# A change to a kernel

A Trainium2 kernel in raw Bass. Each change is traced through the code before it is run; then its result is given, and at the end why.

## The inputs

From the reference program:

~~~python
kernel_name = 'mk_adj_ffn_d1_adj_r2_368e29'
~~~

The reference program's inputs, by name, type and shape:

~~~text
x: float32 [2048, 256]
adj: int32 [2048, 2048]
L0_gnn_W_self: float32 [256, 256]
L0_gnn_b_self: float32 [256]
L0_gnn_W_nb: float32 [256, 256]
L0_gnn_b_nb: float32 [256]
L0_gnn_W_comb: float32 [512, 256]
L0_gnn_b_comb: float32 [256]
L0_ffn_gate_w: float32 [256, 8]
L0_ffn_gate_b: float32 [8]
L0_ffn_w1: float32 [8, 256, 1024]
L0_ffn_b1: float32 [8, 1024]
L0_ffn_w2: float32 [8, 1024, 256]
L0_ffn_b2: float32 [8, 256]
~~~

## The kernel

This version passes the check below. Parts that the changes do not touch are left out, as marked.

~~~python
from contextlib import ExitStack
import concourse.bass as bass
from concourse import mybir
F32 = mybir.dt.float32
F16 = mybir.dt.float16
BF16 = mybir.dt.bfloat16
I32 = mybir.dt.int32
U32 = mybir.dt.uint32
ALU = mybir.AluOpType
ACT = mybir.ActivationFunctionType
AX = mybir.AxisListType.X
RADD = bass.bass_isa.ReduceOp.add
AT = bass.IndirectOffsetOnAxis
P = 128
EPS = 1e-5
TOP_EXP = 15
def wait(eng, sem, value):
    if isinstance(value, int) and value <= 0:
        return
    eng.wait_ge(sem, value)
def gnn_moe_kernel(nc, x, adj, w_self, b_self, w_nb, b_nb, w_comb, b_comb,
                   gate_w, gate_b, w1, b1, w2, b2, out):
    N, D = x.shape
    E, _, I = w1.shape
    KD = D // P
    KI = I // P
    NT = N // P
    HJ = NT // 2
    SLOT_TILES = (2 * N + E * (P - 1)) // P
    BLOCKS = N // P
    ROW = D + 2
    assert NT == 2 * E and BLOCKS * E == P and KD == 2
    hrows = nc.dram_tensor("hrows", [N, ROW], F32, kind="Internal").ap()
    idtab = nc.dram_tensor("idtab", [P, P], I32, kind="Internal").ap()
    idtab_flat = idtab.rearrange("b (s a) -> (b s) a", a=1)
    with ExitStack() as ctx:
        def sb(name, shape, dt):
            return ctx.enter_context(nc.sbuf_tensor(name, shape, dt))
        def psum(name, shape, dt):
            return ctx.enter_context(nc.psum_tensor(name, shape, dt))
        def sem(name):
            return ctx.enter_context(nc.semaphore(name))
# ... lines 43 to 45 left out
        XH = sb("XH", [P, NT, D + 2], F16)
        XL = sb("XL", [P, NT, D], F16)
        adj_rows = sb("adj_rows", [P, 2, N], BF16)
        w_stage = sb("w_stage", [P, 2, KD * I], F32)
        maskT = sb("maskT", [P, 2, NT, P], F16)
        scr1 = W1L[:, E // 2:E].rearrange("p e k i -> p (e k i)").bitcast(F32)
        scr2 = W2S[:, 3 * E // 4:E].rearrange("p e k i -> p (e k i)").bitcast(F32)
        x0 = scr2.rearrange("p (t d) -> p t d", d=D)
# ... lines 54 to 62 left out
        ws_prod = sb("ws_prod", [P, KD, D], F32)
        wn_prod = sb("wn_prod", [P, KD, D], F32)
        bias = sb("bias", [P, D], F32)
        gw = sb("gw", [P, KD, E], F32)
        gb = sb("gb", [P, E], F32)
        bT = sb("bT", [P, NB], F32)
        b1T = bT[:, 0:E * KI].rearrange("p (e c) -> p e c", e=E)
        ident_f = sb("ident_f", [P, P], F32)
        ident_b = sb("ident_b", [P, P], BF16)
        ident_h = sb("ident_h", [P, P], F16)
        before = sb("before", [P, P], BF16)
        ones_b = sb("ones_b", [P, P], BF16)
        iota_e = sb("iota_e", [P, E], F32)
        expert_base = sb("expert_base", [P, E], F32)
        iota_p = sb("iota_p", [P, 1], F32)
        iota_f = sb("iota_f", [P, P], F32)
        slot_ids = sb("slot_ids", [P, NT * 2], I32)
        zero_ids = sb("zero_ids", [P, P], I32)
        minus_half = sb("minus_half", [P, NT], F32)
        ln_stat = sb("ln_stat", [P, NT, 6], F32)
# ... lines 83 to 90 stand in the diff
        h32 = sb("h32", [P, D], F32)
        hT = sb("hT", [P, KD, P], F32)
        hrow = sb("hrow", [P, 2, ROW], F32)
        deg = sb("deg", [P, 2], F32)
        rdeg = sb("rdeg", [P, 2], F32)
# ... lines 96 to 99 left out
        lg = sb("lg", [P, E], F32)
        lmax = sb("lmax", [P, 1], F32)
        lshift = sb("lshift", [P, E], F32)
        pexp = sb("pexp", [P, E], F32)
        psum_e = sb("psum_e", [P, 1], F32)
        prec = sb("prec", [P, 1], F32)
        prob = sb("prob", [P, E], F32)
        top = sb("top", [P, 8], F32)
        top_i = sb("top_i", [P, 8], U32)
        top_f = sb("top_f", [P, 2], F32)
        vdiff = sb("vdiff", [P, 1], F32)
# ... lines 111 to 118 stand in the diff
        dest = sb("dest", [P, 2], F32)
        dest_i = sb("dest_i", [P, 2, 2], I32)
        ssq = sb("ssq", [P, 2], F32)
        fro_now = sb("fro_now", [P, 2], F32)
        fro = sb("fro", [P, 2 * E], F32)
        half_exp = sb("half_exp", [P, 2 * E], I32)
        w_scale = sb("w_scale", [P, 2 * E], I32)
        w_inv = sb("w_inv", [P, 2 * E], I32)
# ... lines 127 to 129 left out
        h_half = sb("h_half", [P, E], I32)
        h_scale = sb("h_scale", [P, E], I32)
        h_inv = sb("h_inv", [P, E], I32)
# ... lines 133 to 156 left out
        ids_now = sb("ids_now", [P, 2, 2], I32)
        src_now = sb("src_now", [P, 2], I32)
        dst_now = sb("dst_now", [P, 2], I32)
        tile_choice = sb("tile_choice", [P, SLOT_TILES], F32)
        tile_expert = sb("tile_expert", [1, SLOT_TILES], I32)
# ... lines 162 to 165 left out
        b2_all = adj_rows[:].rearrange("p u n -> p (u n)").bitcast(F32).rearrange("p (e d) -> p e d", e=E)
        XL_flat = XL[:].rearrange("p t d -> p (t d)")
        mt_flat = maskT[:].rearrange("p u j s -> p (u j s)")
        xg = mt_flat[:, 0:4 * ROW].bitcast(F32).rearrange("p (b d) -> p b d", b=2)
        xgT = mt_flat[:, 2080:3104].rearrange("p (b j s) -> p b j s", b=2, j=4)
        yg = XL_flat[:, 0:1024].bitcast(F32).rearrange("p (b d) -> p b d", b=2)
        y32 = XL_flat[:, 1024:1536].bitcast(F32)
        gate = sb("gate", [P, SLOT_TILES], F32)
# ... lines 174 to 184 stand in the diff
        s_wcomb = sem("s_wcomb")
        s_small = sem("s_small")
        s_const = sem("s_const")
        s_set = sem("s_set")
        s_rstd = sem("s_rstd")
        s_xn = sem("s_xn")
        s_xh = sem("s_xh")
        s_xl = sem("s_xl")
# ... lines 193 to 203 left out
        s_adj = [sem(f"s_adj{u}") for u in range(2)]
        s_w = [sem(f"s_w{u}") for u in range(2)]
        s_x = [sem(f"s_xrow{u}") for u in range(2)]
        s_x1st = [sem(f"s_x1st{u}") for u in range(2)]
        s_hst = [sem(f"s_hst{u}") for u in range(2)]
        s_idst = [sem(f"s_idst{u}") for u in range(2)]
        s_tr = [sem("s_trA"), sem("s_trB")]
        s_mask = [sem("s_maskA"), sem("s_maskB")]
# ... lines 212 to 220 stand in the diff
        s_x1 = sem("s_x1")
        s_ln = sem("s_ln")
        s_ve = sem("s_ve")
        s_rs = sem("s_rs")
        s_h = sem("s_h")
# ... lines 226 to 231 stand in the diff
        s_vdiff = sem("s_vdiff")
        s_ediff = sem("s_ediff")
        s_meta = sem("s_meta")
        s_chosen = sem("s_chosen")
        s_rank = sem("s_rank")
        s_dest = sem("s_dest")
        s_hlo = sem("s_hlo")
        s_hhi = sem("s_hhi")
        s_sq = sem("s_sq")
        s_fro = sem("s_fro")
        s_scl = sem("s_scl")
        s_frc = sem("s_frc")
        s_scale = sem("s_scale")
        s_whi = sem("s_whi")
# ... lines 246 to 258 left out
        s_idn = sem("s_idn")
# ... lines 260 to 279 left out
        def stage_w(u):
            return w_stage[:, u].rearrange("p (k i) -> p k i", k=KD if u == 0 else KI)
        def wsplit(u, e):
            if u == 0:
                hi, lo = W1H[:, e], W1L[:, e]
# ... lines 285 to 298 stand in the diff
        def slot_steps(eng, step, new_round=None, rounds=(SLOT_TILES - 3) // 4, end=SLOT_TILES):
            step(0, 0, 0)
            step(1, 1, 0)
            with eng.Fori(0, rounds) as q:
                if new_round:
                    new_round()
                for j in range(4):
                    step(q * 4 + (2 + j), j % 2, q * 2 + (1 + j // 2))
            if new_round:
                new_round()
            for t in range(2 + 4 * rounds, end):
                step(t, t % 2, t // 2)
# ... lines 311 to 313 left out
        def _(sp):
            for g in range(4):
                sp.dma_start(x0[:, 4 * g:4 * g + 4], x_t[4 * g:4 * g + 4].rearrange("t p d -> p t d")).then_inc(s_xin[g], 16)
# ... lines 317 to 321 left out
            sp.dma_start(bias[:], b_comb.partition_broadcast(P)).then_inc(s_small, 16)
            sp.dma_start(gw[:], gate_w.rearrange("(k p) e -> p k e", p=P)).then_inc(s_small, 16)
            sp.dma_start(gb[:], gate_b.partition_broadcast(P)).then_inc(s_small, 16)
            sp.dma_start(b_rows[0:E * KI, :], b1.rearrange("e (c p) -> (e c) p", p=P)).then_inc(s_small, 16)
            def load_w(i, u, k):
                src = w1_t if u == 0 else w2_t
                e = k
                sp.dma_start(stage_w(u), src[bass.ds(e, 1)].rearrange("a p k i -> p (a k) i")).then_inc(s_w[u], 16)
            load_w(0, 0, 0)
            load_w(1, 1, 0)
            def step(s, u, k):
                if is_step(s, 0, NT - 1):
                    wait(sp, s_h, s - 1)
                    wait(sp, s_x1st[u], 16 * k)
                    sp.dma_start(x1[:, u], x_t[bass.ds(s, 1)].rearrange("t p d -> p (t d)")).then_inc(s_x[u], 16)
                if is_step(s, 1, NT - 2):
                    wait(sp, s_wlo, s)
                    load_w(s + 1, 1 - u, k + u)
# ... lines 340 to 346 stand in the diff
            graph_steps(sp, step)
            sp.wait_ge(s_tr[1], NT)
            sp.dma_start(b2_all, b2.rearrange("e d -> (e d)").partition_broadcast(P).rearrange("p (e d) -> p e d", e=E)).then_inc(s_b2, 16)
        @block.gpsimd
        def _(pool):
            for t in (ident_f, ident_b, ident_h):
                pool.memset(t[:], 0.0).then_inc(s_gps, 1)
            pool.memset(before[:], 1.0).then_inc(s_gps, 1)
# ... lines 355 to 357 left out
            def load_adj(s, u):
                pool.dma_start(adj_rows[:, u], adj_t[bass.ds(s, 1)].rearrange("t p j -> p (t j)")).then_inc(s_adj[u], 16)
            load_adj(0, 0)
            load_adj(1, 1)
            for t in (ident_f, ident_b, ident_h):
# ... lines 363 to 366 left out
            pool.memset(ones_b[:], 1.0).then_inc(s_const, 1)
            pool.memset(XH[:, :, D:D + 2], 1.0).then_inc(s_const, 1)
            pool.memset(chosen_sum[:], 0.0).then_inc(s_const, 1)
            pool.memset(minus_half[:], -0.5).then_inc(s_const, 1)
            pool.iota(iota_e[:], pattern=[[1, E]], base=0, channel_multiplier=0, allow_small_or_imprecise_dtypes=True).then_inc(s_const, 1)
            pool.iota(expert_base[:], pattern=[[N, E]], base=0, channel_multiplier=0, allow_small_or_imprecise_dtypes=True).then_inc(s_const, 1)
            pool.iota(expert_blk[:], pattern=[[BLOCKS, E]], base=0, channel_multiplier=0, allow_small_or_imprecise_dtypes=True).then_inc(s_const, 1)
            pool.iota(iota_p[:], pattern=[[0, 1]], base=0, channel_multiplier=1, allow_small_or_imprecise_dtypes=True).then_inc(s_const, 1)
            pool.iota(iota_f[:], pattern=[[1, P]], base=0, channel_multiplier=0, allow_small_or_imprecise_dtypes=True).then_inc(s_const, 1)
            pool.iota(slot_ids[:].rearrange("p (t c) -> p t c", c=2), pattern=[[2 * P, NT], [1, 2]], base=0, channel_multiplier=2).then_inc(s_const, 1)
            pool.wait_ge(s_const, 14)
            pool.wait_ge(s_set, NT + NT + 1)
            pool.tensor_tensor(ln_rs[:], ln_ve[:], minus_half[:], ALU.pow).then_inc(s_rstd, 1)
            pool.wait_ge(s_b1q, 2)
            pool.partition_all_reduce(b1fro[:], b1q[:], P, RADD).then_inc(s_b1f, 1)
# ... lines 382 to 389 stand in the diff
                    pool.nop(nofuse=True)
                    halves = hrow[:, u, 0:D].bitcast(F16)
                    pool.tensor_copy(halves[:, 0:D], h32[:]).then_inc(s_hhi, 1)
# ... lines 393 to 408 stand in the diff
                    pool.partition_all_reduce(fro_now[:, u:u + 1], ssq[:, u:u + 1], P, RADD).then_inc(s_fro, 1)
                if is_step(s, 1, NT):
# ... lines 411 to 425 stand in the diff
            pool.wait_ge(s_blk, 1)
            pool.indirect_dma_start(out=ids[0:SLOT_TILES, :], out_offset=None, in_=idtab,
                                    in_offset=AT(ap=blk_i[0:SLOT_TILES, 0:1], axis=0)).then_inc(s_ids, 16)
            for u in range(2):
                pool.wait_ge(s_hst[u], 16 * (NT // 2))
                pool.wait_ge(s_x1st[u], 16 * (NT // 2))
            pool.wait_ge(s_table, 1)
            def gather(t, u):
                pool.tensor_copy(src_now[:, u:u + 1], tile_src[:, bass.ds(t, 1)]).then_inc(s_src, 1)
                wait(pool, s_src, t + 1)
                pool.nop(nofuse=True)
                pool.indirect_dma_start(out=xg[:, u], out_offset=None, in_=hrows,
                                        in_offset=AT(ap=src_now[:, u:u + 1], axis=0)).then_inc(s_xg[u], 16)
            def gather_next(t, u):
                wait(pool, s_wsel, t - 1)
                pool.nop(nofuse=True)
# ... lines 442 to 447 left out
            def scatter(t, u):
                pool.tensor_copy(dst_now[:, u:u + 1], tile_dst[:, bass.ds(t, 1)]).then_inc(s_dst, 1)
# ... lines 450 to 455 left out
                pool.indirect_dma_start(out=out, out_offset=AT(ap=dst_now[:, u:u + 1], axis=0),
                                        in_=yg[:, u], in_offset=None, bounds_check=N - 1, oob_is_err=False,
                                        compute_op=ALU.add).then_inc(s_add, 16)
            def step(t, u, k):
                if is_step(t, 0, SLOT_TILES - 4):
                    gather_next(t + 3, 1 - u)
                if is_step(t, 1, SLOT_TILES):
                    scatter(t - 1, 1 - u)
            slot_steps(pool, step, rounds=(SLOT_TILES - 7) // 4, end=SLOT_TILES + 1)
            pool.wait_ge(s_add, 16 * SLOT_TILES)
        @block.scalar
        def _(act):
            act.wait_ge(s_const, 6)
            for i, (src, dst) in enumerate(((bank[2], selfT), (bank[3], nbT))):
                act.wait_ge(s_setT, i + 1)
                act.activation(dst, src[:].rearrange("p (k d) -> p k d", k=KD), ACT.Copy).then_inc(s_setTc, 1)
            for i, (src, dst) in enumerate(((bank[4], ws_prod), (bank[5], wn_prod))):
                act.wait_ge(s_setP, i + 1)
                act.activation(dst[:], src[:].rearrange("p (k d) -> p k d", k=KD), ACT.Copy).then_inc(s_setPc, 1)
            for g in range(4):
                act.wait_ge(s_xn, g + 1)
# ... lines 477 to 506 stand in the diff
            act.wait_ge(s_table, 1)
            def step(t, u, k):
                e = act.value_load(tile_expert[0:1, bass.ds(t, 1)], min_val=0, max_val=E - 1)
                for half in range(2):
                    wait(act, s_mm1[half], t + 1)
                    wait(act, s_hidl[half], t)
                    for c in range(4 * half, 4 * half + 4):
                        src = bank[1 + 2 * u + half][:, (c % 4) * P:(c % 4 + 1) * P]
                        ins = act.activation(act32[:, c], src, ACT.Relu, scale=scaleA[:, bass.ds(e, 1)],
                                             bias=biasA[:, bass.ds(e, 1), c:c + 1].rearrange("p a c -> p (a c)"))
                    ins.then_inc(s_act[half], 1)
            slot_steps(act, step)
        @block.vector
        def _(dve):
            n = 0
            for g in range(4):
                dve.wait_ge(s_xin[g], 16)
                for t in range(4 * g, 4 * g + 4):
                    dve.bn_stats(ln_stat[:, t], x0[:, t]).then_inc(s_set, 1)
                    n += 1
            dve.wait_ge(s_set, n)
            for t in range(NT):
                dve.bn_aggr(ln_mv[:, t], ln_stat[:, t]).then_inc(s_set, 1)
                n += 1
            dve.wait_ge(s_set, n)
            dve.tensor_scalar(ln_ve[:], ln_mv[:, :, 1], EPS, None, ALU.add).then_inc(s_set, 1)
            n += 1
            dve.wait_ge(s_b1T, 1)
            dve.tensor_copy(bT[:], bank[7][:, 0:NB]).then_inc(s_b1q, 1)
            dve.wait_ge(s_b1q, 1)
            dve.wait_ge(s_const, 6)
# ... lines 538 to 554 stand in the diff
            n += 1
# ... lines 556 to 588 stand in the diff
                    dve.scalar_tensor_tensor(out=lo, in0=stage_w(o),
# ... lines 590 to 636 stand in the diff
                                             op0=ALU.max, op1=ALU.add).then_inc(s_x1, 1)
                    wait(dve, s_x1, c + 1)
                    dve.bn_stats(st2[:], x1[:, o]).then_inc(s_ln, 1)
                    wait(dve, s_ln, base + 1)
                    dve.nop(nofuse=True)
# ... lines 642 to 659 stand in the diff
            def link(ins):
                nonlocal n
                ins.then_inc(s_tab, 1)
                n += 1
                dve.wait_ge(s_tab, n)
            link(dve.tensor_copy(cnt[:], cnt_ps))
            link(dve.tensor_scalar(cnt_i[:], cnt[:], float(P - 1), None, ALU.add))
            link(dve.tensor_scalar(tiles_i[:], cnt_i[:], 7, None, ALU.logical_shift_right))
            link(dve.tensor_copy(ntile[:], tiles_i[:]))
            src = ntile[:]
            for i, d in enumerate((1, 2, 4)):
                link(dve.tensor_copy(pfx[:, i, 0:d], src[:, 0:d]))
                link(dve.tensor_tensor(pfx[:, i, d:E], src[:, d:E], src[:, 0:E - d], ALU.add))
                src = pfx[:, i]
            link(dve.tensor_tensor(start_t[:], src, ntile[:], ALU.subtract))
            link(dve.tensor_scalar(past[:], src, iota_p[:], None, ALU.is_le))
# ... lines 676 to 684 left out
            def plink(ins):
                nonlocal m
                ins.then_inc(s_prm, 1)
# ... lines 688 to 741 left out
            def step(t, u, k):
                for half in range(2):
                    part = slice(4 * half, 4 * half + 4)
                    wait(dve, s_act[half], t + 1)
                    wait(dve, s_mm2, t - 1)
                    dve.tensor_copy(hid_h[:, u, part], act32[:, part]).then_inc(s_hidh[half], 1)
                    wait(dve, s_hidh[half], t + 1)
                    dve.tensor_tensor(hid_l[:, u, part], act32[:, part], hid_h[:, u, part], ALU.subtract).then_inc(s_hidl[half], 1)
                    if half == 0 and is_step(t, 0, SLOT_TILES - 2):
                        rows_turned(t + 1, 1 - u)
                if not isinstance(t, int) or t >= 1:
                    rows_out(t - 1, 1 - u)
# ... lines 754 to 756 left out
        def _(pe):
            pe.wait_ge(s_const, 14)
            pe.wait_ge(s_small, 96)
            pe.transpose(bank[7][:, 0:NB], b_rows, ident_f[0:NB, 0:NB]).then_inc(s_b1T, 1)
            pe.wait_ge(s_wself, 32)
            for src, dst in ((raw_self, bank[2]), (raw_nb, bank[3])):
                for kb in range(KD):
                    for ka in range(KD):
                        at = kb * D + ka * P
                        ins = pe.transpose(dst[:, at:at + P], src[:, ka, kb * P:(kb + 1) * P], ident_f[:])
                ins.then_inc(s_setT, 1)
            pe.wait_ge(s_wcomb, 16)
            for i, (src, dst) in enumerate(((selfT, bank[4]), (nbT, bank[5]))):
                pe.wait_ge(s_setTc, i + 1)
                for ka in range(KD):
                    for kb in range(KD):
                        ins = pe.matmul(dst[:, ka * D:(ka + 1) * D], src[:, kb, ka * P:(ka + 1) * P], raw_comb[:, i * KD + kb],
                                        start=(kb == 0), stop=(kb == KD - 1))
                ins.then_inc(s_setP, 1)
            pe.wait_ge(s_bcols, 2 * KD)
            for i in range(2 * KD):
                ins = pe.matmul(bank[6][:, 0:D], bias_cols[:, i], raw_comb[:, i], start=(i == 0), stop=(i == 2 * KD - 1))
            ins.then_inc(s_setP, 1)
# ... lines 780 to 839 stand in the diff
            pe.wait_ge(s_tokf, 1)
            R = SLOT_TILES
            for i in range(3):
                pe.transpose(bank[4][:, 64 * i:64 * i + R], tok_f[0:R, i], ident_f[0:R, 0:R])
            pe.transpose(bank[4][0:1, 192:192 + R], tcol[0:R, 2:3], ident_f[0:R, 0:R]).then_inc(s_tabT, 1)
            def turn_rows(t, u, k):
                wait(pe, s_xg[u], 16 * (k + 1))
                wait(pe, s_xgc, t)
                for j in range(4):
                    ins = pe.transpose(bank[0][:, 64 * j:64 * (j + 1)].bitcast(F16), xg[:, u, j * 64:(j + 1) * 64].bitcast(F16), ident_h[:])
                ins.then_inc(s_xgT, 1)
            def expert_of(t):
                return pe.value_load(tile_expert[0:1, bass.ds(t, 1)], min_val=0, max_val=E - 1)
            def up(e, t, u, c):
# ... lines 854 to 857 left out
                dst = bank[1 + 2 * u + c // 4][:, (c % 4) * P:(c % 4 + 1) * P]
                for kd in range(KD):
                    cols = slice(c * P, (c + 1) * P)
# ... lines 861 to 865 left out
                if c % 4 == 3:
                    ins.then_inc(s_mm1[c // 4], 1)
# ... lines 868 to 885 left out
            def step(t, u, k):
                nonlocal e_last
                e_now = expert_of(t)
                if e_last is None and is_step(t, 1, SLOT_TILES):
                    e_last = expert_of(t - 1)
                for c in range(KI):
                    up(e_now, t, u, c)
                    if is_step(t, 1, SLOT_TILES):
                        down(e_last, t - 1, 1 - u, c)
                    if c == 3 and is_step(t, 0, SLOT_TILES - 2):
                        turn_rows(t + 1, 1 - u, k + u)
                e_last = e_now
# ... lines 898 to 921 left out
~~~

## The check

Each version is built for the chip and then run in the instruction-level simulator with its race detector on. The run must end, and the outputs must be finite and agree with the reference within bounds. A version can fail by a data race, a semaphore race, a deadlock, NaN or inf, wrong values, a read of memory that it has not written, or a refusal by the build. The simulator fills memory that was never written with NaN and refuses most reads of bytes that still belong to an earlier tile. The race detector takes semaphore waits and drains, with what follows from them, as order. Queue order serves between TensorE's matmuls and transposes, except in the row-tile case below; on another engine it does not order a compute instruction's write after an earlier compute instruction's read, whatever the distance. It also counts as data races, when nothing orders them, two engines on one PSUM bank and 32-partition quadrant, reads included; two matmuls from different row tiles of one tiling mode into one bank and quadrant; and two Pool instructions in which different Q7 cores both read or both write the same 16 partitions, the cores being counted from each operand's start partition. A wait on an engine's compute instruction covers its earlier compute instructions. Most reads of SBUF or PSUM bytes last written under another tensor's name are refused, padding included.

## Change 1, to the kernel above

~~~diff
--- before.py
+++ after.py
@@ -83,8 +83,7 @@
         ln_mv = sb("ln_mv", [P, NT, 2], F32)
         ln_ve = sb("ln_ve", [P, NT], F32)
         ln_rs = sb("ln_rs", [P, NT], F32)
-        x32 = sb("x32", [P, D], F32)
-        aggn = sb("aggn", [P, D], F32)
+        mean_nb = sb("mean_nb", [P, D], F32)
         cT = sb("cT", [P, 4, P], F32)
         pre = sb("pre", [P, D], F32)
         x1 = sb("x1", [P, 2, D], F32)
@@ -111,8 +110,8 @@
         ediff = sb("ediff", [P, 1], F32)
         eplus = sb("eplus", [P, 1], F32)
         gate0 = sb("gate0", [P, 1], F32)
-        pick = sb("pick", [P, 2, E], F32)
-        chosen = sb("chosen", [P, E], BF16)
+        pick = sb("pick", [P, 2, 2, E], F32)
+        chosen = sb("chosen", [P, 2, E], BF16)
         chosen_sum = sb("chosen_sum", [P, E], BF16)
         place = sb("place", [P, E], F32)
         pjunk = sb("pjunk", [P, 2, E], F32)
@@ -174,11 +173,11 @@
         bank = [psum(f"bank{i}", [P, 512], F32) for i in range(8)]
         mask_ps = [bank[i][:].bitcast(BF16).rearrange("p (j s) -> p j s", s=P) for i in range(2)]
         agg_ps = [bank[2], bank[3]]
-        trx_ps = bank[4][:].rearrange("p (k s) -> p k s", s=P)
-        pre_ps = bank[5][:, 0:D]
+        deg_ps = bank[4][:, 0:1]
+        pre_ps = bank[5]
         hT_ps = bank[6][:, 0:D].rearrange("p (k s) -> p k s", s=P)
         lg_ps = bank[7][:, 0:E]
-        rank_ps = bank[7][:, 16:16 + E]
+        rank_ps = bank[4][:, 16:16 + E]
         cnt_ps = bank[7][:, 32:32 + E]
         s_xin = [sem(f"s_xin{g}") for g in range(4)]
         s_wself = sem("s_wself")
@@ -212,9 +211,7 @@
         s_agg = sem("s_agg")
         s_deg = sem("s_deg")
         s_rdeg = sem("s_rdeg")
-        s_aggn = sem("s_aggn")
-        s_x32 = sem("s_x32")
-        s_ct = sem("s_ct")
+        s_nb = sem("s_nb")
         s_ctc = sem("s_ctc")
         s_pre = sem("s_pre")
         s_prec = sem("s_prec")
@@ -226,6 +223,8 @@
         s_ht = sem("s_ht")
         s_htc = sem("s_htc")
         s_lg = sem("s_lg")
+        s_lgc = sem("s_lgc")
+        s_slot = sem("s_slot")
         s_gate = sem("s_gate")
         s_shift = sem("s_shift")
         s_pexp = sem("s_pexp")
@@ -285,14 +284,16 @@
             else:
                 hi, lo = W2S[:, e, :, 0:D], W2S[:, e, :, D:2 * D]
             return hi.rearrange("p a k i -> p (a k) i"), lo.rearrange("p a k i -> p (a k) i")
-        LAST = NT + 1
+        ROUTE_LAST = NT + 1
+        RANK_LAST = NT + 2
+        LAST = NT + 3
         def graph_steps(eng, step):
-            for s in range(4):
+            for s in range(6):
                 step(s, s % 2, s // 2)
-            with eng.Fori(0, NT // 2 - 3) as q:
+            with eng.Fori(0, NT // 2 - 5) as q:
                 for u in range(2):
-                    step(q * 2 + (4 + u), u, q + 2)
-            for s in range(NT - 2, NT + 2):
+                    step(q * 2 + (6 + u), u, q + 3)
+            for s in range(NT - 4, LAST + 1):
                 step(s, s % 2, s // 2)
         def is_step(s, lo, hi):
             return not isinstance(s, int) or lo <= s <= hi
@@ -340,7 +341,7 @@
                 if is_step(s, 1, NT):
                     wait(sp, s_x1, s)
                     sp.dma_start(out_t[bass.ds(s - 1, 1)].rearrange("t p d -> p (t d)"), x1[:, 1 - u]).then_inc(s_x1st[1 - u], 16)
-                if is_step(s, 2, LAST):
+                if is_step(s, 2, ROUTE_LAST):
                     wait(sp, s_hlo, s - 1)
                     wait(sp, s_meta, s - 1)
                     sp.dma_start(hrows_t[bass.ds(s - 2, 1)].rearrange("t p d -> p (t d)"), hrow[:, u]).then_inc(s_hst[u], 16)
@@ -382,8 +383,19 @@
             pool.wait_ge(s_xl, 4)
             pool.wait_ge(s_xh, 4)
             pool.wait_ge(s_idz, 16)
+            pool.wait_ge(s_tr[1], 1)
+            load_adj(2, 0)
             def step(s, u, k):
-                if is_step(s, 2, LAST):
+                if is_step(s, 4, LAST):
+                    wait(pool, s_dest, s - 3)
+                    pool.nop(nofuse=True)
+                    pool.tensor_copy(ids_now[:, u], slot_ids[:, bass.ds((s - 4) * 2, 2)]).then_inc(s_idn, 1)
+                    wait(pool, s_idn, s - 3)
+                    pool.nop(nofuse=True)
+                    for c in range(2):
+                        pool.indirect_dma_start(out=idtab_flat, out_offset=AT(ap=dest_i[:, u, c:c + 1], axis=0),
+                                                in_=ids_now[:, u, c:c + 1], in_offset=None).then_inc(s_idst[u], 16)
+                if is_step(s, 2, ROUTE_LAST):
                     wait(pool, s_hst[u], 16 * (k - 1))
                     pool.nop(nofuse=True)
                     wait(pool, s_h, s - 1)
@@ -393,16 +405,10 @@
                     wait(pool, s_hhi, s - 1)
                     pool.nop(nofuse=True)
                     pool.tensor_tensor(halves[:, D:2 * D], h32[:], halves[:, 0:D], ALU.subtract).then_inc(s_hlo, 1)
-                if is_step(s, 0, NT - 1):
-                    wait(pool, s_ct, s)
+                if is_step(s, 0, NT - 4):
+                    wait(pool, s_tr[1], s + 2)
                     pool.nop(nofuse=True)
-                    src_h = XH[:, bass.ds(s, 1), 0:D].rearrange("p a d -> p (a d)")
-                    src_l = XL[:, bass.ds(s, 1), :].rearrange("p a d -> p (a d)")
-                    pool.tensor_tensor(x32[:], src_h, src_l, ALU.add).then_inc(s_x32, 1)
-                if is_step(s, 0, NT - 3):
-                    wait(pool, s_tr[1], s + 1)
-                    pool.nop(nofuse=True)
-                    load_adj(s + 2, u)
+                    load_adj(s + 3, 1 - u)
                 if is_step(s, 0, NT - 1):
                     wait(pool, s_sq, s + 1)
                     pool.nop(nofuse=True)
@@ -411,15 +417,6 @@
                     wait(pool, s_ve, s)
                     pool.nop(nofuse=True)
                     pool.tensor_tensor(rs2[:, 1 - u:2 - u], ve2[:, 1 - u:2 - u], minus_half[:, 0:1], ALU.pow).then_inc(s_rs, 1)
-                if is_step(s, 2, LAST):
-                    wait(pool, s_dest, s - 1)
-                    pool.nop(nofuse=True)
-                    pool.tensor_copy(ids_now[:, u], slot_ids[:, bass.ds((s - 2) * 2, 2)]).then_inc(s_idn, 1)
-                    wait(pool, s_idn, s - 1)
-                    pool.nop(nofuse=True)
-                    for c in range(2):
-                        pool.indirect_dma_start(out=idtab_flat, out_offset=AT(ap=dest_i[:, u, c:c + 1], axis=0),
-                                                in_=ids_now[:, u, c:c + 1], in_offset=None).then_inc(s_idst[u], 16)
             graph_steps(pool, step)
             for u in range(2):
                 pool.wait_ge(s_idst[u], 32 * (NT // 2))
@@ -477,30 +474,32 @@
                 act.activation(XH[:, 4 * g:4 * g + 4, 0:D], x0[:, 4 * g:4 * g + 4], ACT.Copy).then_inc(s_xh, 1)
             def step(s, u, k):
                 if is_step(s, 1, NT):
-                    wait(act, s_rdeg, s)
-                    wait(act, s_ct, s - 1)
-                    act.activation(aggn[:], agg_ps[1 - u][:, 0:D], ACT.Copy, scale=rdeg[:, 1 - u:2 - u]).then_inc(s_aggn, 1)
-                    wait(act, s_ct, s)
+                    wait(act, s_agg, s)
                     wait(act, s_pre, s - 1)
-                    act.activation(cT[:], trx_ps, ACT.Copy).then_inc(s_ctc, 1)
-                if is_step(s, 2, LAST):
+                    act.activation(cT[:], agg_ps[1 - u][:].rearrange("p (k s) -> p k s", s=P), ACT.Copy).then_inc(s_ctc, 1)
+                    hi, _ = wsplit(1 - u, bass.ds(k if u else k - 1, 1))
+                    wait(act, s_scale, s)
+                    act.activation(hi, stage_w(1 - u), ACT.Copy,
+                                   scale=w_scale[:, bass.ds(s - 1, 1)].bitcast(F32)).then_inc(s_whi, 1)
+                if is_step(s, 0, NT - 1):
+                    junk, _ = wsplit(u, bass.ds(k, 1))
+                    wait(act, s_w[u], 16 * (k + 1))
+                    wait(act, s_frc, s - 1)
+                    act.activation(junk, stage_w(u), ACT.Square, accum_out=ssq[:, u:u + 1]).then_inc(s_sq, 1)
+                if is_step(s, 2, ROUTE_LAST):
                     wait(act, s_ht, s - 1)
                     wait(act, s_lg, s - 2)
                     act.activation(hT[:], hT_ps, ACT.Copy).then_inc(s_htc, 1)
-                if is_step(s, 0, NT - 1):
-                    hi, _ = wsplit(u, bass.ds(k, 1))
-                    wait(act, s_w[u], 16 * (k + 1))
-                    wait(act, s_fro, s - 1)
-                    act.activation(hi, stage_w(u), ACT.Square, accum_out=ssq[:, u:u + 1]).then_inc(s_sq, 1)
-                if is_step(s, 2, LAST):
+                if is_step(s, 1, NT):
+                    wait(act, s_pre, s)
+                    wait(act, s_rdeg, s)
+                    wait(act, s_prec, s - 1)
+                    act.activation(mean_nb[:], pre_ps[:, 0:D], ACT.Copy, scale=rdeg[:, 1 - u:2 - u]).then_inc(s_nb, 1)
+                if is_step(s, 2, ROUTE_LAST):
                     wait(act, s_shift, s - 1)
                     act.activation(pexp[:], lshift[:], ACT.Exp, accum_out=psum_e[:]).then_inc(s_pexp, 1)
                     wait(act, s_vdiff, s - 1)
                     act.activation(ediff[:], vdiff[:], ACT.Exp).then_inc(s_ediff, 1)
-                if is_step(s, 0, NT - 1):
-                    wait(act, s_scale, s + 1)
-                    act.activation(hi, stage_w(u), ACT.Copy,
-                                   scale=w_scale[:, bass.ds(s, 1)].bitcast(F32)).then_inc(s_whi, 1)
             graph_steps(act, step)
             act.wait_ge(s_param, 1)
             act.wait_ge(s_wlo, NT)
@@ -538,17 +537,20 @@
             for i in range(2 * KD):
                 dve.tensor_scalar(bias_cols[:, i], ones_b[:], bT[:, E * KI + i:E * KI + i + 1], None, ALU.mult).then_inc(s_bcols, 1)
             dve.wait_ge(s_rstd, 1)
-            for g in range(4):
-                for t in range(4 * g, 4 * g + 4):
-                    ins = dve.tensor_scalar(x0[:, t], x0[:, t], ln_mv[:, t, 0:1], ln_rs[:, t:t + 1], ALU.subtract, ALU.mult)
-                    if t % 4 < 3:
-                        ins.then_inc(s_set, 1)
-                        n += 1
-                ins.then_inc(s_xn, 1)
-                dve.wait_ge(s_set, n)
-                dve.wait_ge(s_xn, g + 1)
-                dve.wait_ge(s_xh, g + 1)
-                dve.tensor_tensor(XL[:, 4 * g:4 * g + 4], x0[:, 4 * g:4 * g + 4], XH[:, 4 * g:4 * g + 4, 0:D], ALU.subtract).then_inc(s_xl, 1)
+            for g in range(5):
+                if g < 4:
+                    for t in range(4 * g, 4 * g + 4):
+                        ins = dve.tensor_scalar(x0[:, t], x0[:, t], ln_mv[:, t, 0:1], ln_rs[:, t:t + 1], ALU.subtract, ALU.mult)
+                        if t % 4 < 3:
+                            ins.then_inc(s_set, 1)
+                            n += 1
+                    ins.then_inc(s_xn, 1)
+                if g >= 1:
+                    part = slice(4 * g - 4, 4 * g)
+                    dve.wait_ge(s_set, n)
+                    dve.wait_ge(s_xn, g)
+                    dve.wait_ge(s_xh, g)
+                    dve.tensor_tensor(XL[:, part], x0[:, part], XH[:, part, 0:D], ALU.subtract).then_inc(s_xl, 1)
             dve.wait_ge(s_setP, 3)
             dve.tensor_tensor(bias[:], bank[6][:, 0:D], bias[:], ALU.add).then_inc(s_bias, 1)
             dve.tensor_tensor(b1sq, bT[:, 0:E * KI], bT[:, 0:E * KI], ALU.mult).then_inc(s_set, 1)
@@ -556,33 +558,51 @@
             dve.wait_ge(s_set, n)
             dve.tensor_reduce(b1q[:], b1sq.rearrange("p (e c) -> p e c", e=E), AX, ALU.add).then_inc(s_b1q, 1)
             dve.wait_ge(s_bias, 1)
-            GATE = 15
+            GATE = 11
+            SLOT = 3
             LN = 2
+            def mask(s, u):
+                for half in range(2):
+                    wait(dve, s_tr[half], s + 1)
+                    wait(dve, s_agg, s - 1)
+                    dve.tensor_scalar(maskT[:, u, HJ * half:HJ * (half + 1)], mask_ps[half], 0.0, None,
+                                      ALU.is_gt).then_inc(s_mask[half], 1)
+            mask(0, 0)
             def step(s, u, k):
                 o = 1 - u
                 if is_step(s, 1, NT):
-                    wait(dve, s_agg, s)
-                    dve.tensor_scalar(deg[:, o:o + 1], agg_ps[o][:, D:D + 1], 1.0, None, ALU.max).then_inc(s_deg, 1)
-                    wait(dve, s_deg, s)
-                    dve.reciprocal(rdeg[:, o:o + 1], deg[:, o:o + 1]).then_inc(s_rdeg, 1)
-                if is_step(s, 2, LAST):
+                    col = bass.ds(s - 1, 1)
+                    wait(dve, s_fro, s)
+                    dve.tensor_scalar(half_exp[:, col], fro_now[:, o:o + 1].bitcast(I32), 24, None, ALU.logical_shift_right).then_inc(s_scl, 1)
+                    wait(dve, s_scl, s)
+                    dve.tensor_scalar(w_scale[:, col], half_exp[:, col], -float(2 ** 23), float((189 + TOP_EXP) * 2 ** 23),
+                                      ALU.mult, ALU.add).then_inc(s_scale, 1)
+                    dve.tensor_copy(fro[:, col], fro_now[:, o:o + 1]).then_inc(s_frc, 1)
+                if is_step(s, 2, ROUTE_LAST):
                     wait(dve, s_rs, s - 1)
                     wait(dve, s_ht, s - 2)
                     wait(dve, s_hlo, s - 2)
                     dve.tensor_scalar(h32[:], x1[:, u], mv2[:, u, 0:1], rs2[:, u:u + 1], ALU.subtract, ALU.mult).then_inc(s_h, 1)
-                if is_step(s, 0, NT - 1):
-                    for half in range(2):
-                        wait(dve, s_tr[half], s + 1)
-                        wait(dve, s_agg, s - 1)
-                        dve.tensor_scalar(maskT[:, u, HJ * half:HJ * (half + 1)], mask_ps[half], 0.0, None,
-                                          ALU.is_gt).then_inc(s_mask[half], 1)
-                    col = bass.ds(s, 1)
-                    wait(dve, s_fro, s + 1)
-                    dve.tensor_copy(fro[:, col], fro_now[:, u:u + 1]).then_inc(s_frc, 1)
-                    dve.tensor_scalar(half_exp[:, col], fro_now[:, u:u + 1].bitcast(I32), 24, None, ALU.logical_shift_right).then_inc(s_scl, 1)
-                    wait(dve, s_scl, s + 1)
-                    dve.tensor_scalar(w_scale[:, col], half_exp[:, col], -float(2 ** 23), float((189 + TOP_EXP) * 2 ** 23),
-                                      ALU.mult, ALU.add).then_inc(s_scale, 1)
+                if is_step(s, 1, NT):
+                    wait(dve, s_agg, s)
+                    wait(dve, s_nb, s - 2)
+                    dve.tensor_scalar(deg[:, o:o + 1], deg_ps, 1.0, None, ALU.max).then_inc(s_deg, 1)
+                    wait(dve, s_deg, s)
+                    dve.reciprocal(rdeg[:, o:o + 1], deg[:, o:o + 1]).then_inc(s_rdeg, 1)
+                if is_step(s, 4, LAST):
+                    r, base = s - 4, (s - 4) * SLOT
+                    wait(dve, s_rank, r + 1)
+                    dve.tensor_tensor(place[:], rank_ps, expert_base[:], ALU.add).then_inc(s_slot, 1)
+                    dve.tensor_tensor(chosen_sum[:], chosen_sum[:], chosen[:, u], ALU.add).then_inc(s_slot, 1)
+                    wait(dve, s_slot, base + 1)
+                    for c in range(2):
+                        ins = dve.tensor_tensor_reduce(pjunk[:, c], place[:], pick[:, u, c], 1.0, 0.0, ALU.mult, ALU.add, dest[:, c:c + 1])
+                    ins.then_inc(s_slot, 1)
+                    wait(dve, s_slot, base + 3)
+                    wait(dve, s_idst[u], 32 * (k - 2))
+                    dve.tensor_copy(dest_i[:, u], dest[:]).then_inc(s_dest, 1)
+                if is_step(s, 0, NT - 2):
+                    mask(s + 1, o)
                 if is_step(s, 1, NT):
                     hi, lo = wsplit(o, bass.ds(k if u else k - 1, 1))
                     wait(dve, s_whi, s)
@@ -590,47 +610,9 @@
                                              scalar=w_scale[:, bass.ds(s - 1, 1)].bitcast(F32),
                                              in1=hi,
                                              op0=ALU.mult, op1=ALU.subtract).then_inc(s_wlo, 1)
-                if is_step(s, 2, LAST):
-                    r = s - 2
-                    base, i = r * GATE, 0
-                    wait(dve, s_lg, r + 1)
-                    dve.tensor_tensor(lg[:], lg_ps, gb[:], ALU.add).then_inc(s_gate, 1)
-                    wait(dve, s_gate, base + 1)
-                    dve.tensor_reduce(lmax[:], lg[:], AX, ALU.max).then_inc(s_gate, 1)
-                    wait(dve, s_gate, base + 2)
-                    dve.tensor_scalar(lshift[:], lg[:], lmax[:], None, ALU.subtract).then_inc(s_shift, 1)
-                    wait(dve, s_pexp, r + 1)
-                    dve.reciprocal(prec[:], psum_e[:]).then_inc(s_gate, 1)
-                    wait(dve, s_gate, base + 3)
-                    dve.tensor_scalar(prob[:], pexp[:], prec[:], None, ALU.mult).then_inc(s_gate, 1)
-                    wait(dve, s_gate, base + 4)
-                    dve.nop(nofuse=True)
-                    dve.max(top[:], prob[:]).then_inc(s_gate, 1)
-                    wait(dve, s_gate, base + 5)
-                    dve.tensor_tensor(vdiff[:], top[:, 1:2], top[:, 0:1], ALU.subtract).then_inc(s_vdiff, 1)
-                    dve.max_index(top_i[:], top[:], prob[:]).then_inc(s_gate, 1)
-                    wait(dve, s_gate, base + 6)
-                    dve.tensor_copy(top_f[:], top_i[:, 0:2]).then_inc(s_gate, 1)
-                    wait(dve, s_gate, base + 7)
-                    for c in range(2):
-                        dve.tensor_scalar(pick[:, c], iota_e[:], top_f[:, c:c + 1], None, ALU.is_equal).then_inc(s_gate, 1)
-                    wait(dve, s_gate, base + 9)
-                    wait(dve, s_rank, r)
-                    dve.tensor_tensor(chosen[:], pick[:, 0], pick[:, 1], ALU.add).then_inc(s_chosen, 1)
-                    wait(dve, s_ediff, r + 1)
-                    dve.tensor_scalar(eplus[:], ediff[:], 1.0, None, ALU.add).then_inc(s_gate, 1)
-                    wait(dve, s_gate, base + 10)
-                    dve.reciprocal(gate0[:], eplus[:]).then_inc(s_gate, 1)
-                    wait(dve, s_gate, base + 11)
-                    wait(dve, s_hst[u], 16 * (k - 1))
-                    meta = hrow[:, u, D:ROW]
-                    dve.tensor_copy(meta[:, 0:1], gate0[:]).then_inc(s_gate, 1)
-                    dve.scalar_tensor_tensor(out=meta[:, 1:2], in0=ediff[:], scalar=-1.0, in1=gate0[:],
-                                             op0=ALU.add, op1=ALU.mult).then_inc(s_meta, 1)
-                if is_step(s, 1, NT):
                     c, base = s - 1, (s - 1) * LN
-                    wait(dve, s_pre, c + 1)
-                    dve.tensor_tensor(pre[:], pre_ps, bias[:], ALU.add).then_inc(s_prec, 1)
+                    wait(dve, s_nb, c + 1)
+                    dve.tensor_tensor(pre[:], mean_nb[:], pre_ps[:, D:2 * D], ALU.add).then_inc(s_prec, 1)
                     wait(dve, s_prec, c + 1)
                     wait(dve, s_x[o], 16 * (k + u))
                     dve.scalar_tensor_tensor(out=x1[:, o], in0=pre[:], scalar=0.0, in1=x1[:, o],
@@ -642,18 +624,43 @@
                     dve.bn_aggr(mv2[:, o], st2[:]).then_inc(s_ln, 1)
                     wait(dve, s_ln, base + 2)
                     dve.tensor_scalar(ve2[:, o:o + 1], mv2[:, o, 1:2], EPS, None, ALU.add).then_inc(s_ve, 1)
-                if is_step(s, 2, LAST):
-                    r, base = s - 2, (s - 2) * GATE
-                    wait(dve, s_rank, r + 1)
-                    dve.tensor_tensor(place[:], rank_ps, expert_base[:], ALU.add).then_inc(s_gate, 1)
-                    dve.tensor_tensor(chosen_sum[:], chosen_sum[:], chosen[:], ALU.add).then_inc(s_gate, 1)
-                    wait(dve, s_gate, base + 13)
+                if is_step(s, 2, ROUTE_LAST):
+                    r = s - 2
+                    base = r * GATE
+                    wait(dve, s_lg, r + 1)
+                    dve.tensor_tensor(lg[:], lg_ps, gb[:], ALU.add).then_inc(s_lgc, 1)
+                    wait(dve, s_lgc, r + 1)
+                    dve.tensor_reduce(lmax[:], lg[:], AX, ALU.max).then_inc(s_gate, 1)
+                    wait(dve, s_gate, base + 1)
+                    dve.tensor_scalar(lshift[:], lg[:], lmax[:], None, ALU.subtract).then_inc(s_shift, 1)
+                    wait(dve, s_pexp, r + 1)
+                    dve.reciprocal(prec[:], psum_e[:]).then_inc(s_gate, 1)
+                    wait(dve, s_gate, base + 2)
+                    dve.tensor_scalar(prob[:], pexp[:], prec[:], None, ALU.mult).then_inc(s_gate, 1)
+                    wait(dve, s_gate, base + 3)
+                    dve.nop(nofuse=True)
+                    dve.max(top[:], prob[:]).then_inc(s_gate, 1)
+                    wait(dve, s_gate, base + 4)
+                    dve.tensor_tensor(vdiff[:], top[:, 1:2], top[:, 0:1], ALU.subtract).then_inc(s_vdiff, 1)
+                    dve.max_index(top_i[:], top[:], prob[:]).then_inc(s_gate, 1)
+                    wait(dve, s_gate, base + 5)
+                    dve.tensor_copy(top_f[:], top_i[:, 0:2]).then_inc(s_gate, 1)
+                    wait(dve, s_gate, base + 6)
                     for c in range(2):
-                        ins = dve.tensor_tensor_reduce(pjunk[:, c], place[:], pick[:, c], 1.0, 0.0, ALU.mult, ALU.add, dest[:, c:c + 1])
-                    ins.then_inc(s_gate, 1)
-                    wait(dve, s_gate, base + 15)
-                    wait(dve, s_idst[u], 32 * (k - 1))
-                    dve.tensor_copy(dest_i[:, u], dest[:]).then_inc(s_dest, 1)
+                        dve.tensor_scalar(pick[:, u, c], iota_e[:], top_f[:, c:c + 1], None, ALU.is_equal).then_inc(s_gate, 1)
+                    wait(dve, s_gate, base + 8)
+                    wait(dve, s_rank, r - 1)
+                    dve.tensor_tensor(chosen[:, u], pick[:, u, 0], pick[:, u, 1], ALU.add).then_inc(s_chosen, 1)
+                    wait(dve, s_ediff, r + 1)
+                    dve.tensor_scalar(eplus[:], ediff[:], 1.0, None, ALU.add).then_inc(s_gate, 1)
+                    wait(dve, s_gate, base + 9)
+                    dve.reciprocal(gate0[:], eplus[:]).then_inc(s_gate, 1)
+                    wait(dve, s_gate, base + 10)
+                    wait(dve, s_hst[u], 16 * (k - 1))
+                    meta = hrow[:, u, D:ROW]
+                    dve.tensor_copy(meta[:, 0:1], gate0[:]).then_inc(s_gate, 1)
+                    dve.scalar_tensor_tensor(out=meta[:, 1:2], in0=ediff[:], scalar=-1.0, in1=gate0[:],
+                                             op0=ALU.add, op1=ALU.mult).then_inc(s_meta, 1)
             graph_steps(dve, step)
             dve.wait_ge(s_cnt, 1)
             n = 0
@@ -780,60 +787,68 @@
             pe.wait_ge(s_setPc, 2)
             pe.wait_ge(s_bias, 1)
             pe.wait_ge(s_b1q, 1)
+            def transpose_rows(s, u, k):
+                wait(pe, s_adj[u], 16 * (k + 1))
+                for half in range(2):
+                    wait(pe, s_mask[half], s)
+                    for j in range(HJ):
+                        at = (half * HJ + j) * P
+                        ins = pe.transpose(mask_ps[half][:, j], adj_rows[:, u, at:at + P], ident_b[:])
+                    ins.then_inc(s_tr[half], 1)
             def aggregate(s, u, half):
                 for j in range(HJ * half, HJ * (half + 1)):
                     if isinstance(s, int) and s == 0 and j % 4 == 0:
                         pe.wait_ge(s_xl, j // 4 + 1)
-                    pe.matmul(agg_ps[u][:, 0:D + 1], maskT[:, u, j], XH[:, j, 0:D + 1], start=(j == 0), stop=False)
-                    ins = pe.matmul(agg_ps[u][:, 0:D], maskT[:, u, j], XL[:, j], start=False, stop=(j == NT - 1))
-                return ins
+                    for kd in range(KD):
+                        cols = slice(kd * P, (kd + 1) * P)
+                        pe.matmul(agg_ps[u][:, cols], XH[:, j, cols], maskT[:, u, j], start=(j == 0 and kd == 0), stop=False)
+                        pe.matmul(agg_ps[u][:, cols], XL[:, j, cols], maskT[:, u, j], start=False, stop=(j == NT - 1 and kd == KD - 1))
+            transpose_rows(0, 0, 0)
             def step(s, u, k):
                 if is_step(s, 0, NT - 1):
-                    wait(pe, s_adj[u], 16 * (k + 1))
-                    for half in range(2):
-                        wait(pe, s_mask[half], s)
-                        for j in range(HJ):
-                            at = (half * HJ + j) * P
-                            ins = pe.transpose(mask_ps[half][:, j], adj_rows[:, u, at:at + P], ident_b[:])
-                        ins.then_inc(s_tr[half], 1)
-                if is_step(s, 1, NT):
-                    wait(pe, s_aggn, s)
-                    wait(pe, s_x32, s)
+                    wait(pe, s_mask[0], s + 1)
                     wait(pe, s_ctc, s - 1)
-                    for i, src in enumerate((aggn, x32)):
-                        for kd in range(KD):
-                            ins = pe.transpose(trx_ps[:, i * KD + kd], src[:, kd * P:(kd + 1) * P], ident_f[:])
-                    ins.then_inc(s_ct, 1)
-                if is_step(s, 2, LAST):
+                    aggregate(s, u, 0)
+                if is_step(s, 0, NT - 2):
+                    transpose_rows(s + 1, 1 - u, k + u)
+                if is_step(s, 0, NT - 1):
+                    wait(pe, s_mask[1], s + 1)
+                    aggregate(s, u, 1)
+                    for kd in range(KD):
+                        cols = slice(kd * P, (kd + 1) * P)
+                        dst = agg_ps[u][:, D + kd * P:D + (kd + 1) * P]
+                        pe.matmul(dst, XH[:, bass.ds(s, 1), cols].rearrange("p a d -> p (a d)"), ident_h[:], start=True, stop=False)
+                        ins = pe.matmul(dst, XL[:, bass.ds(s, 1), cols].rearrange("p a d -> p (a d)"), ident_h[:], start=False, stop=True)
+                    wait(pe, s_rdeg, s)
+                    wait(pe, s_dest, s - 4)
+                    for j in range(NT):
+                        ins = pe.matmul(deg_ps, maskT[:, u, j], XH[:, j, D:D + 1], start=(j == 0), stop=(j == NT - 1))
+                    ins.then_inc(s_agg, 1)
+                if is_step(s, 3, RANK_LAST):
+                    wait(pe, s_chosen, s - 2)
+                    wait(pe, s_dest, s - 3)
+                    pe.matmul(rank_ps, before[:], chosen[:, 1 - u], start=True, stop=False)
+                    pe.matmul(rank_ps, ones_b[:], chosen_sum[:], start=False, stop=True).then_inc(s_rank, 1)
+                if is_step(s, 2, ROUTE_LAST):
                     wait(pe, s_h, s - 1)
                     wait(pe, s_htc, s - 2)
                     for kd in range(KD):
                         ins = pe.transpose(hT_ps[:, kd], h32[:, kd * P:(kd + 1) * P], ident_f[:])
                     ins.then_inc(s_ht, 1)
-                if is_step(s, 0, NT - 1):
-                    wait(pe, s_mask[0], s + 1)
-                    wait(pe, s_aggn, s - 1)
-                    aggregate(s, u, 0)
-                if is_step(s, 2, LAST):
+                if is_step(s, 1, NT):
+                    wait(pe, s_ctc, s)
+                    wait(pe, s_prec, s - 1)
+                    for kd in range(KD):
+                        pe.matmul(pre_ps[:, 0:D], cT[:, kd], wn_prod[:, kd], start=(kd == 0), stop=(kd == KD - 1))
+                    for kd in range(KD):
+                        pe.matmul(pre_ps[:, D:2 * D], cT[:, KD + kd], ws_prod[:, kd], start=(kd == 0), stop=False)
+                    pe.matmul(pre_ps[:, D:2 * D], ident_f[:], bias[:], start=False, stop=True).then_inc(s_pre, 1)
+                if is_step(s, 2, ROUTE_LAST):
                     wait(pe, s_htc, s - 1)
-                    wait(pe, s_dest, s - 2)
+                    wait(pe, s_lgc, s - 2)
                     for kd in range(KD):
                         ins = pe.matmul(lg_ps, hT[:, kd], gw[:, kd], start=(kd == 0), stop=(kd == KD - 1))
                     ins.then_inc(s_lg, 1)
-                if is_step(s, 1, NT):
-                    wait(pe, s_ctc, s)
-                    wait(pe, s_prec, s - 1)
-                    for i in range(2 * KD):
-                        prod = wn_prod if i < KD else ws_prod
-                        ins = pe.matmul(pre_ps, cT[:, i], prod[:, i % KD], start=(i == 0), stop=(i == 2 * KD - 1))
-                    ins.then_inc(s_pre, 1)
-                if is_step(s, 2, LAST):
-                    wait(pe, s_chosen, s - 1)
-                    pe.matmul(rank_ps, before[:], chosen[:], start=True, stop=False)
-                    pe.matmul(rank_ps, ones_b[:], chosen_sum[:], start=False, stop=True).then_inc(s_rank, 1)
-                if is_step(s, 0, NT - 1):
-                    wait(pe, s_mask[1], s + 1)
-                    aggregate(s, u, 1).then_inc(s_agg, 1)
             graph_steps(pe, step)
             pe.wait_ge(s_dest, NT)
             pe.matmul(cnt_ps, ones_b[:], chosen_sum[:], start=True, stop=True).then_inc(s_cnt, 1)
~~~

### Trace

1. Hunks in order.
- `x32`, `aggn` go, `mean_nb` comes; `pick`, `chosen` gain a slot index.
- `deg_ps` = bank[4][:, 0:1], `rank_ps` = bank[4][:, 16:24], `pre_ps` = all of bank 5.
- New semaphores `s_nb`, `s_lgc`, `s_slot`.
- `graph_steps` runs s = 0..19.
- SP: hrow store bounded by ROUTE_LAST.
- Pool: `load_adj(2, 0)` hoisted, id scatter lags 4, `x32` block goes.
- ACT: `cT` from `agg_ps`, scaled copy lags one step, `mean_nb` copy.
- DVE: setup loop skewed, `mask`, deg, rank and gate blocks reordered.
- PE: transposed aggregation, identity matmuls, deg, rank, pre groups.

2. Sizes. NT = 2E, BLOCKS·E = 128 give E = 8, NT = 16, D = 256, HJ = 8. The loop covers s = 6..11 (3 trips), k = q+3 = s//2. The tail is 12..19. All `is_step` ranges (widest bounds 4 and NT-4 = 12) contain 6..11, and waits such as s-4 are positive there.

3. Bank 4, deg write against DVE reads. PE step s writes `deg_ps` after `wait(pe, s_rdeg, s)` and `wait(pe, s_dest, s - 4)`. `s_rdeg` = s comes from DVE step s, covering its deg read of tile s-1. DVE step t reads `rank_ps` and raises `s_dest` to t-3. So PE step s, waiting for s-4, is ordered after the rank read of DVE step s-1. Is it ordered against the rank read of DVE step s? That read waits `s_rank` ≥ s-3, raised by PE step s-1 (step t raises it to t-2). Nothing more holds it. At s = 4: DVE step 4 runs `reciprocal(rdeg...)`, `s_rdeg` = 4, and goes on to `wait(dve, s_rank, 1)`, met by PE step 3, then `tensor_tensor(place[:], rank_ps, ...)` reads bank 4. PE step 4 has `s_rdeg` ≥ 4 and `wait(pe, s_dest, 0)`, which `wait` drops, and writes `deg_ps`.

4. Does another wait of PE step 4 order it? Before the deg group stand `s_mask[0]` ≥ 5, `s_ctc` ≥ 3, `s_adj`, the waits of `transpose_rows(5)` (`s_mask[half]` ≥ 5), and `s_mask[1]` ≥ 5. `mask(0, 0)` gives 1, DVE step t gives t+2, so 5 comes from DVE step 3. `mask(5)` of DVE step 4 gives 6, first awaited in PE step 5. `s_adj` for tile 5 follows `s_tr[1]` ≥ 4, earlier still. In the other direction, the DVE rank read in step 4 has seen `s_agg` ≥ 4, raised by PE step 3; PE step 4 raises it to 5. `s_fro` ≥ 4, `s_rs` ≥ 3 and `s_nb` ≥ 2 derive from ACT and Pool steps 3 or earlier. So the write of column 0 and the read of columns 16..23 of bank 4, all four quadrants, are unordered. The Trainium skill, "PSUM — Partial Sum Buffer", states that two engines on one bank and quadrant collide even at disjoint columns, and the check counts this as a data race. It recurs for s = 4..15; at s = 8 the wait is `s_dest` ≥ 4, from DVE step 7, again one short.

5. Bank 4, rank write. PE step s waits `s_dest` ≥ s-3, DVE step s, which covers that step's deg and rank reads. But DVE step s+1 reads `deg_ps` after `s_agg` ≥ s+1, raised by the deg group of PE step s, which precedes the rank matmuls of the same step. At s = 3: PE waits `s_chosen` ≥ 1 (end of DVE step 2) and writes `rank_ps`; DVE step 4 reads `deg_ps` after `s_agg` ≥ 4. Earlier waits of DVE step 4: `s_ht` ≥ 2 comes from PE step 3's hT transposes, issued after the rank matmuls, and a wait on an engine's compute instruction covers its earlier compute instructions. `wait(dve, s_ht, s - 2)` precedes the deg read, so this pair is ordered, for s+1 ≤ 16 too.

6. Does the run reach step 4? Order within step s: DVE `s_fro` ≥ s needs Pool step s-1, needing ACT `s_sq` step s-1. ACT step s `cT` needs PE step s-1; `s_scale` ≥ s is the first DVE block. PE step s deg needs `s_rdeg` s, early DVE step s. `transpose_rows(s+1)` needs mask count s+1, from DVE step s-1; `mask(s+1)` in DVE step s needs `s_tr` ≥ s+2, PE step s, and `s_agg` ≥ s. PE rank needs `s_dest` s-3 and `s_chosen` s-2 (DVE step s-1). ACT hT copy needs PE hT (after `s_h`), `mean_nb` needs `s_pre`, DVE `pre` needs `s_nb`, lg follows `s_htc`, ACT exp follows `s_shift`. Pool step s starts with `s_dest` s-3, and DVE reaches that block needing only Pool step s-1 (`s_rs` ≥ s-1, `s_hlo` ≥ s-2). No cycle forms.

7. Adjacency loads. Tile t goes to slot t%2: `load_adj(2, 0)` after `s_tr[1]` ≥ 1; step s loads s+3 into 1-u after `s_tr[1]` ≥ s+2, tile s+1 transposed, same slot. Last is s = 12, tile 15. PE waits 16·(k+u+1) for tile s+1: tile 3 needs 32 on slot 1, its second load. The counts match.

8. Accumulation bits. In `agg_ps[u]` only j = 0, kd = 0 has `start=True`; kd = 1 finds bits clear and overwrites, then adds. The identity groups start after aggregation has been issued in full and clear bits only. The same holds for the two halves of bank 5. `agg_ps[u]` rewrite waits `s_ctc` ≥ s-1, the copy of tile s-2. `cT` slots 0,1 hold the neighbour sums, 2,3 hold x transposed, matching `wn_prod` and `ws_prod`; scaling by `rdeg` after the product is per row and equivalent.

9. Bank 5. PE write waits `s_prec` ≥ s-1; ACT reads after `s_pre` ≥ s and `s_prec` ≥ s-1; DVE reads after `s_nb` ≥ s. The three engines take turns. Bank 7: `lg_ps` rewrite waits `s_lgc` ≥ s-2.

10. Counts. `s_gate` per step: 1+1+1+1+1+1+2+1+1+1 = 11 = GATE. `s_slot`: 3 = SLOT. `s_idst[u]` ≥ 32(k-2): step 6 waits 32 for step 4's scatter. `s_dest` ends at 16. The rank matmul of tile r reads `chosen_sum` after `s_dest` ≥ r, which follows the add of tile r-1; the add of tile r follows `s_rank` ≥ r+1. `chosen[:, u]` rewrite follows `s_rank` ≥ r-1 on PE; the DVE read of it earlier in the same step is covered by `s_slot` ≥ base+3. `ids_now[:, u]` is covered through `s_dest`, which follows the `s_idst` wait.

11. Weights. `ssq[:, u]` rewrite waits `s_frc` ≥ s-1, which follows `s_fro` ≥ s-1. `fro_now[:, u]` rewrite follows `s_sq`, hence `s_frc` ≥ s-1, the last read of item s-2. The scaled copy into `hi` follows `s_scale`, which follows `s_sq`. In setup, group g-1's XL waits `s_xh` ≥ g.

12. Weighing. The run should reach step 4 without a hang, and counts and values hold. There the `deg_ps` matmuls on PE and the DVE read of `rank_ps` share bank 4 with no order either way, on every schedule. The forecast is a data race, a PSUM bank conflict.

Verdict before the run: it fails with a data race (chance of passing: 6 in 100).

### Result

The version failed with a data race.

~~~text
PsumBankConflict: PSUM bank conflict (core 0): PE WRITE(bank4) and the earlier DVE READ(bank4) both use PSUM bank 4, partitions 0-31, and nothing orders them: the earlier instruction is DVE instruction #145 and engine PE is only synchronized with DVE instructions through #144.
Prior Instruction I-2044 : DVE TensorTensor wait:S[s_rank]>=1 out=[dt.float32@place_set:[[8, 128], [1, 8]]] in=[dt.float32@bank4_set+16:[[512, 128], [1, 8]], dt.float32@expert_base_set:[[8, 128], [1, 8]]] op=AluOpType.add  update:S[s_slot]++1
Current Instruction I-3938 :  PE Matmult wait:S[s_rdeg]>=4 out=[dt.float32@bank4_set:[[512, 128], [1, 1]]] in=[dt.float16@XH_set+256:[[4128, 128], [1, 1]], dt.float16@maskT_set:[[4096, 128], [1, 128]]] start_tensor_calc=True stop_tensor_calc=False tile_size=(128, 128) tile_position=(0, 0) 
~~~

## Trying a fix

Steps 3 and 4 found it: the prior read is place's at s = 4 (DVE #145, s_rank >= 1), the current write a deg_ps matmul, s_rdeg >= 4; PE knows DVE through #144. The deg group's s_dest wait must count the same step's rank read: s - 3.

~~~diff
--- before.py
+++ after.py
@@ -821,5 +821,5 @@
                         ins = pe.matmul(dst, XL[:, bass.ds(s, 1), cols].rearrange("p a d -> p (a d)"), ident_h[:], start=False, stop=True)
                     wait(pe, s_rdeg, s)
-                    wait(pe, s_dest, s - 4)
+                    wait(pe, s_dest, s - 3)
                     for j in range(NT):
                         ins = pe.matmul(deg_ps, maskT[:, u, j], XH[:, j, D:D + 1], start=(j == 0), stop=(j == NT - 1))
~~~

DVE step s raises s_dest to s - 3 after its rank read, so the deg write now follows it. The risk is a cycle: up to that increment, DVE step s needs only s_agg >= s, s_rank >= s - 3 and s_ht >= s - 2 from PE, all of PE step s - 1. The highest count, 12 at s = 15, is reached. A fault hidden behind step 4 remains possible, but the other recounted waits hold. Chance of passing: 85 in 100.

The patched version passed the check.

The run confirms that `wait(pe, s_dest, s - 3)` closes the conflict and that no cycle or second fault stands behind it; the patched version was not run on a chip. It cures the fault. It gives up the overlap of the deg matmuls with that step's rank read, and also with the `dest_i` copy and its `s_idst` wait, though for s = 4..15 the rank matmuls awaited the same count just below. No other printed place needs mending.

## Why change 1 failed

The rule comes from the check and the Trainium skill, "PSUM — Partial Sum Buffer": two engines must not use one bank and quadrant at once, even at disjoint columns. Before the change `rank_ps` lay in bank 7, where `wait(pe, s_dest, s - 2)` held the `lg_ps` matmuls.

On a chip, if the two accesses overlap, that page gives a collision error and mostly wrong data for the reader.

The trace in hindsight. The forecast was right. Steps 3 and 4 decided it, naming the pair and the loop step that the message reports. The failing run settles step 6 only up to s = 4; the patched version ran to the end, so no cycle forms later either. The patch adds no wait on DVE and none on PE between the rank matmuls and the hT transposes, so that run also bears out step 5's closure by `s_ht` past step 4. Step 5 credits `s_dest` ≥ s-3 with covering DVE step s's deg read before the rank write; at s = 3 that wait is dropped, and `s_rdeg` ≥ 3 ahead of the deg matmuls orders the pair. Step 2 took `HJ`, NT = 16 and E = 8 from printed asserts and size lines; step 8's match of `cT` slots to `wn_prod` and `ws_prod` rested on left-out `raw_self` and `raw_nb` loads, and the values passed.

To carry over. When a change moves a PSUM tensor into a bank that already holds another, list every engine's access to that bank in the shared quadrants per step, whatever the columns, and recount each lagged wait such as `s - 4` to the step that really raises it, noting the steps where the value is 0 or less and the wait vanishes.
